# A change to a kernel

A Trainium2 kernel in Tile. Each change is traced through the code before it is run; then its result is given, and at the end why.

## The inputs

From the reference program:

~~~python
kernel_name = 'mk_conv_preact_d1_conv_nchw512_2eafdf'
def setup_inputs(seed: int = 0):
    np.random.seed(seed)
    _w = jnp.asarray
    def _rec_inputs():
        import jax
        import jax.numpy as jnp
        _gk = jax.random.key(seed)
        x = -0.0002928 + 1 * jax.random.normal(jax.random.fold_in(_gk, 1), (8, 512, 32, 32), jnp.float32)
        return x
    x = _rec_inputs()
    def _L0_conv_setup():
        import jax, jax.numpy as jnp
        import numpy as np
        B, C1, C2, N, F, HEADS, E = (8, 512, 512, 2, 32, 4, 0.5)
        C = int(C2 * E)
        HD = C // HEADS
        BN_EPS = 0.001
        def conv2d(x, w, pad):
            return jax.lax.conv_general_dilated(x, w, (1, 1), [(pad, pad), (pad, pad)], dimension_numbers=('NCHW', 'OIHW', 'NCHW'))
        def bn_eval(x, p):
            g, b, m, v = p
            s = (g / jnp.sqrt(v + BN_EPS))[:, None, None]
            return (x - m[:, None, None]) * s + b[:, None, None]
        def cbs(x, w, p, pad):
            return jax.nn.silu(bn_eval(conv2d(x, w, pad), p))
        def bot_attention(x, qkv_w, rw, rh):
            b, c, h, w = x.shape
            hw = h * w
            qkv = conv2d(x, qkv_w, 0).reshape(b, 3, HEADS, HD, hw)
            q, k, v = (qkv[:, 0], qkv[:, 1], qkv[:, 2])
            r = (rw + rh).reshape(1, HEADS, HD, hw)
            logits = jnp.einsum('bhdi,bhdj->bhij', q, k + r) * HD ** (-0.5)
            a = jax.nn.softmax(logits, axis=-1)
            out = jnp.einsum('bhij,bhdj->bhdi', a, v)
            return out.reshape(b, c, h, w)
        key = jax.random.key(seed)
        ks = iter(jax.random.split(key, 32))
        def nrm(shape, s=0.05):
            return jax.random.normal(next(ks), shape, jnp.float32) * s
        def bnp(cc):
            return jnp.stack([1.0 + 0.1 * jax.random.normal(next(ks), (cc,), jnp.float32), 0.1 * jax.random.normal(next(ks), (cc,), jnp.float32), 0.1 * jax.random.normal(next(ks), (cc,), jnp.float32), 0.5 + jax.random.uniform(next(ks), (cc,), jnp.float32)])
        return {'x': jax.random.normal(next(ks), (B, C1, F, F), jnp.float32), 'cv1_w': nrm((2 * C, C1, 1, 1)), 'cv1_bn': bnp(2 * C), 'cv2_w': nrm((C2, (2 + N) * C, 1, 1)), 'cv2_bn': bnp(C2), 'm_cv1_w': nrm((N, C, C, 3, 3)), 'm_cv1_bn': jnp.stack([bnp(C) for _ in range(N)]), 'm_qkv_w': nrm((N, 3 * C, C, 1, 1)), 'm_rw': jax.random.normal(next(ks), (N, 1, HEADS, HD, 1, F), jnp.float32), 'm_rh': jax.random.normal(next(ks), (N, 1, HEADS, HD, F, 1), jnp.float32), 'm_cv2_w': nrm((N, C, C, 1, 1)), 'm_cv2_bn': jnp.stack([bnp(C) for _ in range(N)])}
    _L0_conv_all = _L0_conv_setup()
    _L0_conv_in = {k: v for k, v in _L0_conv_all.items() if k in ('cv1_w', 'cv1_bn', 'cv2_w', 'cv2_bn', 'm_cv1_w', 'm_cv1_bn', 'm_qkv_w', 'm_rw', 'm_rh', 'm_cv2_w', 'm_cv2_bn', )}
    del _L0_conv_all
    return {
        "x": x,
        "L0_conv_cv1_w": _L0_conv_in["cv1_w"],
        "L0_conv_cv1_bn": _L0_conv_in["cv1_bn"],
        "L0_conv_cv2_w": _L0_conv_in["cv2_w"],
        "L0_conv_cv2_bn": _L0_conv_in["cv2_bn"],
        "L0_conv_m_cv1_w": _L0_conv_in["m_cv1_w"],
        "L0_conv_m_cv1_bn": _L0_conv_in["m_cv1_bn"],
        "L0_conv_m_qkv_w": _L0_conv_in["m_qkv_w"],
        "L0_conv_m_rw": _L0_conv_in["m_rw"],
        "L0_conv_m_rh": _L0_conv_in["m_rh"],
        "L0_conv_m_cv2_w": _L0_conv_in["m_cv2_w"],
        "L0_conv_m_cv2_bn": _L0_conv_in["m_cv2_bn"],
    }
~~~

## The kernel

This version passes the check below. Parts that the changes do not touch are left out, as marked.

~~~python
from contextlib import ExitStack
from types import SimpleNamespace
import concourse.bass as bass
import concourse.tile as tile
from concourse import mybir
from concourse._compat import with_exitstack
from concourse.bass import ts
from concourse.masks import make_identity
F32 = mybir.dt.float32
I32 = mybir.dt.int32
AF = mybir.ActivationFunctionType
ALU = mybir.AluOpType
AX = mybir.AxisListType
PSUM = bass.MemoryType.PSUM
PE = mybir.EngineType.PE
P = 128
BN_EPS = 1e-3
GN_EPS = 1e-5
GROUP = 16
HD = 64
SUM_MAX, SUM_MIN = 1e18, 1e-18
@with_exitstack
# ... lines 23 to 38 left out
):
    nc = tc.nc
    B, C1, HW = x.shape
    C2 = out.shape[1]
    N, C = m_cv1_w.shape[:2]
    F = m_rw.shape[2]
    NX = C1 // P
    NM = C // P
    NO = C2 // P
    NJ = HW // P
    HALF = 512
    NH = HW // HALF
    ROWS = HALF // F
    SCALE = HD**-0.5
    NPOS = 6
    NT = F // 4
    const = ctx.enter_context(tc.tile_pool(name="const", bufs=1))
    fast = ctx.enter_context(ExitStack())
    act = fast.enter_context(tc.tile_pool(name="act", bufs=1))
    def load_x(pool, b, c, bufs):
        xt = pool.tile([P, HW], F32, tag="x", name="x", bufs=bufs)
        src = x[b, ts(c, P), :] if isinstance(b, int) else x[bass.ds(b, 1), ts(c, P), :][0]
        nc.sync.dma_start(xt, src)
        return xt
    xs = [load_x(act, 0, c, NX) for c in range(NX)]
    def ring(shape, name):
        return const.tile(shape, F32, tag="u", name=name, bufs=4)
    def load_w1():
        w = ring([P, NX, 2 * C], "w1")
        nc.sync.dma_start(w, cv1_w.rearrange("(k p) o -> p k o", p=P))
        return w
    def load_w2():
        nk = (2 + N) * NM // 2
        ws = [ring([P, nk, C2], f"w2_{i}") for i in range(2)]
        for i, w in enumerate(ws):
            nc.sync.dma_start(w, cv2_w[ts(i, nk * P), :].rearrange("(k p) o -> p k o", p=P))
        return ws
    w1 = load_w1()
    bn_chunks = []
    def bn_slot(src, n):
        at = len(bn_chunks)
        for c in range(n):
            bn_chunks.append(src[ts(c, P), :])
        return at
    bn_cv1 = bn_slot(cv1_bn, NX)
    bn_m1 = [bn_slot(m_cv1_bn[n], NM) for n in range(N)]
    bn_m2 = [bn_slot(m_cv2_bn[n], NM) for n in range(N)]
    bn_cv2 = bn_slot(cv2_bn, NO)
    NBN = len(bn_chunks)
    bnp = const.tile([P, NBN, 4], F32, name="bnp")
    for i, src in enumerate(bn_chunks):
        nc.gpsimd.dma_start(bnp[:, i, :], src)
    qkv_sb = const.tile([P, N, NM, 3 * C], F32, name="qkv_sb")
    m2_sb = const.tile([P, N, NM, C], F32, name="m2_sb")
    rw_sb = const.tile([P, N, NM, F], F32, name="rw_sb")
    rh_sb = const.tile([P, N, NM, F], F32, name="rh_sb")
    def load_bottleneck(n):
        nc.sync.dma_start(qkv_sb[:, n], m_qkv_w[n].rearrange("(k p) o -> p k o", p=P))
        nc.sync.dma_start(rw_sb[:, n], m_rw[n].rearrange("(k p) f -> p k f", p=P))
        nc.sync.dma_start(rh_sb[:, n], m_rh[n].rearrange("(k p) f -> p k f", p=P))
        nc.sync.dma_start(m2_sb[:, n], m_cv2_w[n].rearrange("(k p) o -> p k o", p=P))
    ident = const.tile([P, P], F32, name="ident")
    make_identity(nc, ident)
    ones = const.tile([P, HD], F32, name="ones")
    nc.gpsimd.memset(ones, 1.0)
    gmat = const.tile([P, P // GROUP, GROUP], F32, name="gmat")
# ... lines 105 to 114 left out
    mhalf = const.tile([P, max(NBN, NX)], F32, name="mhalf")
    nc.gpsimd.memset(mhalf, -0.5)
    ypad = []
    for n in range(N + 1):
        yp = const.tile([P, NM, F + 2, F], F32, name=f"ypad{n}")
        for c in range(NM):
            nc.gpsimd.memset(yp[:, c, 0, :], 0.0)
            nc.gpsimd.memset(yp[:, c, F + 1, :], 0.0)
        ypad.append(yp)
    sh = const.tile([P, NBN], F32, name="sh")
    bh = const.tile([P, NBN], F32, name="bh")
    rstd = const.tile([P, NBN], F32, name="rstd")
    nc.vector.tensor_scalar(rstd, bnp[:, :, 3], BN_EPS, None, ALU.add)
    nc.gpsimd.tensor_tensor(rstd, rstd, mhalf[:, :NBN], ALU.pow)
    nc.vector.scalar_tensor_tensor(sh, bnp[:, :, 0], 0.5, rstd, ALU.mult, ALU.mult)
    nc.vector.tensor_tensor(bh, bnp[:, :, 2], sh, ALU.mult)
    nc.vector.scalar_tensor_tensor(bh, bnp[:, :, 1], 0.5, bh, ALU.mult, ALU.subtract)
    for at in bn_m1:
        nc.vector.tensor_scalar(sh[:, at : at + NM], sh[:, at : at + NM], 1 / 24, None, ALU.mult)
    u_dram = [
        [[tc.dram_tile([P, NPOS, 3, P], F32, name=f"u{n}{oc}{k}") for k in range(NM)] for oc in range(NM)]
        for n in range(N)
    ]
    def make_u(n, oc, k):
        raw = act.tile([P, 9, P], F32, tag="pt", name="raw", bufs=3)
        nc.sync.dma_start(raw, m_cv1_w[n, ts(k, P), :, ts(oc, P)])
        g0, g1, g2 = (raw[:, 3 * r : 3 * r + 3, :] for r in range(3))
        u = ring([P, NPOS, 3, P], "u_new")
        tmp = act.tile([P, 3, 3, P], F32, tag="wt", name="u_tmp", bufs=1)
        even, odd, wide = tmp[:, 0], tmp[:, 1], tmp[:, 2]
        nc.scalar.mul(u[:, 0], g0, 6.0)
        nc.scalar.mul(u[:, 5], g2, 24.0)
        nc.scalar.mul(odd, g1, -4.0)
        nc.vector.tensor_tensor(even, g0, g2, ALU.add)
        nc.vector.scalar_tensor_tensor(u[:, 1], even, -4.0, odd, ALU.mult, ALU.add)
        nc.vector.scalar_tensor_tensor(u[:, 2], even, -4.0, odd, ALU.mult, ALU.subtract)
        nc.vector.scalar_tensor_tensor(wide, g2, 4.0, g0, ALU.mult, ALU.add)
        nc.vector.scalar_tensor_tensor(u[:, 3], g1, 2.0, wide, ALU.mult, ALU.add)
        nc.vector.scalar_tensor_tensor(u[:, 4], g1, -2.0, wide, ALU.mult, ALU.add)
        nc.gpsimd.dma_start(u_dram[n][oc][k], u)
        return u
    def load_u(n, oc, k):
        u = ring([P, NPOS, 3, P], "u")
        nc.sync.dma_start(u, u_dram[n][oc][k])
        return u
    NSUM = B * N * NM * NH
    QP = 2 * HALF // P
    sums_all = const.tile([P, NSUM, QP], F32, name="sums_all")
    def img(ap):
        return ap.rearrange("p (h w) -> p h w", w=F)
    def inner(yp, c, half):
        return yp[:, c, 1 + half * ROWS : 1 + (half + 1) * ROWS, :].rearrange("p h w -> p (h w)")
    def stages(act, small, ps_big, ps_av, n_pt):
        def silu_parts(ps, k):
            h = act.tile([P, HALF], F32, tag="h", name="h", bufs=2)
            t = act.tile([P, HALF], F32, tag="t", name="t", bufs=2)
            nc.scalar.activation(h, ps, AF.Identity, scale=sh[:, k : k + 1], bias=bh[:, k : k + 1])
            nc.scalar.activation(t, h, AF.Tanh)
            return h, t
        def silu(dst, ps, k):
            h, t = silu_parts(ps, k)
            nc.vector.scalar_tensor_tensor(dst, t, 1.0, h, ALU.add, ALU.mult)
        def conv1x1(w_of, rhs_of, nk, ks=None, ps=None):
            if ps is None:
                ps = ps_big.tile([P, NH, HALF], F32, tag="big", name="ps")
            for k in range(nk) if ks is None else ks:
                for half in range(NH):
                    nc.tensor.matmul(
                        ps[:, half, :], w_of(k), rhs_of(k, half), start=(k == 0), stop=(k == nk - 1)
                    )
            return ps
        def rows_in(yp, k):
            v = act.tile([P, NPOS, NT, F + 2], F32, tag="pt", name="v_in", bufs=n_pt)
            nc.gpsimd.memset(v[:, :, :, 0:1], 0.0)
            nc.gpsimd.memset(v[:, :, :, F + 1 : F + 2], 0.0)
            tmp = act.tile([P, 3, NT, 2, F], F32, tag="wt", name="w_tmp", bufs=1)
            y = yp[:, k]
            def rows(a, n=1, step=1):
                return bass.AP(
                    tensor=y.tensor, offset=y[:, a : a + 1, :].offset,
                    ap=[y.ap[0], [4 * F, NT], [step * F, n], [1, F]],
                )
            def flat(ap):
                return ap.rearrange("p t a w -> p t (a w)")
            ba, ec, g = tmp[:, 0], tmp[:, 1], tmp[:, 2]
            nc.vector.scalar_tensor_tensor(
                flat(ba), flat(rows(1, 2)), -4.0, flat(rows(3, 2)), ALU.mult, ALU.add
            )
            nc.vector.tensor_tensor(flat(ec), flat(rows(3, 2)), flat(rows(1, 2)), ALU.subtract)
            nc.vector.tensor_tensor(g, rows(0, 2, 5), rows(2, 2), ALU.subtract)
            def to(pos):
                return v[:, pos, :, 1 : F + 1]
            stt, tt = nc.vector.scalar_tensor_tensor, nc.vector.tensor_tensor
            b_, a_, e_, c_, g0, g1 = ba[:, :, 0], ba[:, :, 1], ec[:, :, 0], ec[:, :, 1], g[:, :, 0], g[:, :, 1]
            tt(to(1), a_, b_, ALU.add)
            tt(to(2), a_, b_, ALU.subtract)
            stt(to(3), e_, 2.0, c_, ALU.mult, ALU.add)
            stt(to(4), e_, -2.0, c_, ALU.mult, ALU.add)
            stt(to(0), g0, 4.0, c_, ALU.mult, ALU.add)
            stt(to(5), e_, -4.0, g1, ALU.mult, ALU.add)
            return v
        def rows_out(dst, mid, end):
            m24 = act.tile([P, 2, NT * F], F32, tag="rs", name="m24", bufs=2)
            nc.scalar.copy(m24, mid[:, 1::2, :])
            sd = act.tile([P, 2, 2, NT * F], F32, tag="acc", name="sd", bufs=2)
            nc.vector.tensor_tensor(sd[:, :, 0], mid[:, 0::2, :], m24, ALU.add)
            nc.vector.tensor_tensor(sd[:, :, 1], mid[:, 0::2, :], m24, ALU.subtract)
            s_, d_, big_s, big_d = sd[:, 0, 0], sd[:, 0, 1], sd[:, 1, 0], sd[:, 1, 1]
            ends = act.tile([P, 2, NT * F], F32, tag="rs", name="ends", bufs=2)
            nc.vector.tensor_tensor(ends, end, sd[:, 0], ALU.add)
            def to(r):
                return dst.rearrange("p (t r w) -> p t r w", r=4, w=F)[:, :, r, :]
            def tiles(ap):
                return ap.rearrange("p (t w) -> p t w", w=F)
            stt = nc.vector.scalar_tensor_tensor
            nc.vector.tensor_tensor(to(0), tiles(ends[:, 0]), tiles(big_s), ALU.add)
            stt(to(1), tiles(big_d), 2.0, tiles(d_), ALU.mult, ALU.add)
            stt(to(2), tiles(big_s), 4.0, tiles(s_), ALU.mult, ALU.add)
            stt(to(3), tiles(big_d), 8.0, tiles(ends[:, 1]), ALU.mult, ALU.add)
        def gn_stats(mv, c, xt):
            st = small.tile([P, NH, 6], F32, tag="st", name="st")
            for half in range(NH):
                nc.vector.bn_stats(st[:, half, :], xt[:, ts(half, HALF)])
            nc.vector.bn_aggr(mv[:, c, :], st.rearrange("p a b -> p (a b)"))
        def gn_mean(mv):
            ps = ps_big.tile([P, NX], F32, tag="big", name="gm_ps")
            nc.tensor.matmul(ps, gmat, mv[:, :, 0], start=True, stop=True)
            gm = small.tile([P, NX], F32, tag="gm", name="gm")
            dev = small.tile([P, NX], F32, tag="dev", name="dev")
            nc.vector.tensor_copy(gm, ps)
            nc.vector.tensor_tensor(dev, mv[:, :, 0], gm, ALU.subtract)
            nc.vector.tensor_tensor(dev, dev, dev, ALU.mult)
            nc.vector.tensor_tensor(dev, dev, mv[:, :, 1], ALU.add)
            return gm, dev
        def gn_rstd(dev):
            ps = ps_big.tile([P, NX], F32, tag="big", name="gv_ps")
            nc.tensor.matmul(ps, gmat, dev, start=True, stop=True)
            gr = small.tile([P, NX], F32, tag="gr", name="gr")
            nc.vector.tensor_scalar(gr, ps, GN_EPS, None, ALU.add)
            nc.gpsimd.tensor_tensor(gr, gr, mhalf[:, :NX], ALU.pow)
            return gr
        def group_norm(xts):
            mv = small.tile([P, NX, 2], F32, tag="mv", name="mv", bufs=2)
            def stats(cs):
                for c in cs:
                    gn_stats(mv, c, xts[c])
            def apply(cs, gm, gr):
                for c in cs:
                    last = nc.vector.tensor_scalar(
                        xts[c], xts[c], gm[:, c : c + 1], gr[:, c : c + 1], ALU.subtract, ALU.mult
                    )
                return last
            stats(range(NX // 2))
            yield
            stats(range(NX // 2, NX))
            gm, dev = gn_mean(mv)
            yield
            gr = gn_rstd(dev)
            apply(range(NX // 2), gm, gr)
            yield
            yield apply(range(NX // 2, NX), gm, gr)
        def project(n, z):
            q = act.tile([P, NM, HW], F32, tag="q", name="q")
            kr = act.tile([P, NM, HW], F32, tag="k", name="kr")
            vT = act.tile([P, NJ, C], F32, tag="v", name="vT")
# ... lines 280 to 296 left out
            for j0 in range(0, NJ, per):
                ps = ps_big.tile([P, per, C], F32, tag="big", name="v_ps")
# ... lines 299 to 309 left out
        def attention_fast(n, z, at, behind):
            q, kr, vT = project(n, z)
            ao = act.tile([P, NM, HW], F32, tag="z", name="ao")
            groups = [(c, half) for c in range(NM) for half in range(NH)]
            steps = [(g, j) for g in range(len(groups)) for j in range(NJ)]
            PAIR = 2
            pairs = [steps[i : i + PAIR] for i in range(0, len(steps), PAIR)]
            pts, accs, avs = {}, {}, {}
            def logits(pair):
                g, j0 = pair[0]
                c, half = groups[g]
                pt = act.tile([P, PAIR, 2, HALF], F32, tag="pt", name="pt", bufs=n_pt)
                pts[pair[0]] = pt
                for i, (_, j) in enumerate(pair):
                    ps = ps_big.tile([P, 2, HALF], F32, tag="big", name="l_ps")
# ... lines 325 to 333 left out
                if j0 == 0:
                    accs[g] = act.tile([P, 2, HALF], F32, tag="acc", name="acc", bufs=2)
# ... lines 336 to 339 left out
            def times_v(pair):
# ... lines 341 to 343 left out
                if j0 == 0:
                    avs[g] = ps_av.tile([P, 2, HALF], F32, tag="av", name="av_ps")
# ... lines 346 to 359 left out
            def sums(g):
                ps = ps_big.tile([P, 2, HALF], F32, tag="big", name="s_ps")
# ... lines 362 to 370 left out
                rows = [act.tile([P, HALF], F32, tag=t, name="s_row", bufs=2) for t in ("h", "t")]
# ... lines 372 to 376 left out
            def total(g, s_dram):
                cs = small.tile([P, 2, QP], F32, tag="cs", name="cs", bufs=2)
                nc.sync.dma_start(cs, s_dram.rearrange("k h (i r) -> (h i) k r", r=QP))
                nc.vector.tensor_tensor(sums_all[:, at + g, :], cs[:, 0], cs[:, 1], ALU.add)
                return sums_all[:, at + g, :]
            def spread(g, s_dram):
                rs = act.tile([P, HALF], F32, tag="rs", name="rs", bufs=2)
                rc = small.tile([P, QP], F32, tag="rc", name="rc", bufs=2)
                nc.vector.reciprocal(rc, total(g, s_dram))
                r_dram = tc.dram_tile([2, HALF], F32, name=f"r_dram{at + g}")
                nc.sync.dma_start(r_dram.rearrange("h (i r) -> (h i) r", r=QP), rc)
                for hd in range(2):
                    nc.sync.dma_start(
                        rs[hd * HD : (hd + 1) * HD, :], r_dram[hd : hd + 1, :].to_broadcast([HD, HALF])
                    )
                return rs
            def scale(g, rs):
                c, half = groups[g]
                dst = ao[:, c, ts(half, HALF)]
                nc.vector.tensor_tensor(dst, dst, rs, ALU.mult)
            NQ = NJ // PAIR
# ... lines 398 to 422 left out
            rs = act.tile([P, HALF], F32, tag="rs", name="rs", bufs=2)
# ... lines 424 to 427 left out
        def attention_general(n, z):
            IB = 256
            NIB = HW // IB
            NIC = IB // P
            q, kr, vT = project(n, z)
            ao = act.tile([P, NM, HW], F32, tag="z", name="ao")
            for c in range(NM):
                for ib in range(NIB):
                    sums = small.tile([P, NIC, 2], F32, tag="sums", name="sums")
                    pts = [act.tile([P, NJ, IB], F32, tag="pt", name="gpt", bufs=n_pt) for _ in range(2)]
                    for ic in range(NIC):
                        i0 = ib * IB + ic * P
                        for hd in range(2):
                            r = slice(hd * HD, (hd + 1) * HD)
                            ps = ps_big.tile([P, NH, HALF], F32, tag="big", name="l_ps")
                            for half in range(NH):
                                nc.tensor.matmul(
                                    ps[:, half, :], q[r, c, i0 : i0 + P], kr[r, c, ts(half, HALF)],
                                    start=True, stop=True,
                                )
                            nm = small.tile([P, 1], F32, tag="nm", name="nm")
                            flat = ps.rearrange("p a b -> p (a b)")
                            nc.vector.tensor_reduce(nm, flat, AX.X, ALU.max, negate=True)
                            nc.vector.tensor_scalar(nm, nm, SCALE, None, ALU.mult)
                            e = act.tile([P, HW], F32, tag="e", name="e", bufs=1)
                            nc.scalar.activation(
                                e, flat, AF.Exp, bias=nm, scale=SCALE, accum_out=sums[:, ic, hd : hd + 1]
                            )
                            for g in range(0, NJ, 4):
                                tp = ps_av.tile([P, 4, P], F32, tag="av", name="tp")
                                for j in range(4):
                                    nc.tensor.transpose(tp[:, j, :], e[:, ts(g + j, P)], ident)
                                nc.vector.tensor_copy(pts[hd][:, g : g + 4, ts(ic, P)], tp)
                    ri = small.tile([P, NIC, 2], F32, tag="ri", name="ri")
                    nc.vector.reciprocal(ri, sums)
                    rb = small.tile([P, NIC, 2, HD], F32, tag="rb", name="rb", bufs=2)
                    nc.gpsimd.tensor_copy(rb, ri.unsqueeze(3).to_broadcast([P, NIC, 2, HD]))
                    ps = ps_av.tile([P, 2, IB], F32, tag="av", name="av_ps")
                    for ic in range(NIC):
                        nc.tensor.matmul(
                            ps[:, 1, ts(ic, P)], rb[:, ic].rearrange("p a b -> p (a b)"), ident,
                            start=True, stop=True,
                        )
                    for hd in range(2):
                        for j in range(NJ):
                            o = c * P + hd * HD
                            nc.tensor.matmul(
                                ps[hd * HD : (hd + 1) * HD, 0, :], vT[:, j, o : o + HD], pts[hd][:, j, :],
                                start=(j == 0), stop=(j == NJ - 1),
                            )
                    rs = small.tile([P, IB], F32, tag="rs", name="rs", bufs=2)
                    nc.scalar.copy(rs, ps[:, 1, :])
                    nc.vector.tensor_tensor(ao[:, c, ts(ib, IB)], ps[:, 0, :], rs, ALU.mult)
            return ao
        def cv1(w, xts, y0, y1, ocs):
            for oc in ocs:
                ps = conv1x1(lambda k: w[:, k, ts(oc, P)], lambda k, half: xts[k][:, ts(half, HALF)], NX)
                for half in range(NH):
                    dst = y0[:, oc, ts(half, HALF)] if oc < NM else inner(y1, oc - NM, half)
                    silu(dst, ps[:, half, :], bn_cv1 + oc)
        def conv3x3(n, vs, u_of):
            z = act.tile([P, NM, HW], F32, tag="z", name="z")
            for oc in range(NM):
                us = [u_of(oc, k) for k in range(NM)]
                mid = ps_big.tile([P, 4, NT * F], F32, tag="big", name="c3_mid")
                if oc % 2 == 0:
                    end = ps_av.tile([P, 2, NT * F], F32, tag="av", name="c3_end")
                else:
                    end = ps_big.tile([P, 2, NT * F], F32, tag="big", name="c3_end")
                for pos in (1, 2, 3, 4, 0, 5):
                    dst = mid[:, pos - 1, :] if 0 < pos < 5 else end[:, pos // 5, :]
                    for i in range(NM * 3):
                        k, dx = divmod(i, 3)
                        nc.tensor.matmul(
                            dst, us[k][:, pos, dx, :], vs[k][:, pos, :, dx : dx + F],
                            start=(i == 0), stop=(i == NM * 3 - 1),
                        )
                rows_out(z[:, oc, :], mid, end)
                k = bn_m1[n] + oc
                for half in range(NH):
                    part = z[:, oc, ts(half, HALF)]
                    t = act.tile([P, HALF], F32, tag="t", name="t", bufs=2)
                    nc.scalar.activation(t, part, AF.Tanh, scale=sh[:, k : k + 1], bias=bh[:, k : k + 1])
                    nc.vector.tensor_scalar(
                        part, part, sh[:, k : k + 1], bh[:, k : k + 1], ALU.mult, ALU.add
                    )
                    nc.vector.scalar_tensor_tensor(part, t, 1.0, part, ALU.add, ALU.mult)
            return z
        def m2(n, ao, yi, dst_of):
            pss = [ps_big.tile([P, NH, HALF], F32, tag="big", name="m2_ps") for _ in range(NM)]
            for half in range(NH):
                for oc in range(NM):
                    for k in range(NM):
                        nc.tensor.matmul(
                            pss[oc][:, half, :], m2_sb[:, n, k, ts(oc, P)], ao[:, k, ts(half, HALF)],
                            start=(k == 0), stop=(k == NM - 1),
                        )
            for half in range(NH):
                for oc in range(NM):
                    h, t = silu_parts(pss[oc][:, half, :], bn_m2[n] + oc)
                    nc.vector.scalar_tensor_tensor(t, t, 1.0, h, ALU.add, ALU.mult)
                    last = nc.vector.tensor_tensor(dst_of(oc, half), t, inner(yi, oc, half), ALU.add)
            return last
        def cv2_products(w2, ys, oc, ks, ps=None):
            def cat(k, half):
                part, c = divmod(k, NM)
                if part in (1, 2):
                    return inner(ys[part], c, half)
                return ys[part][:, c, ts(half, HALF)]
            nk = (2 + N) * NM
            return conv1x1(lambda k: w2[2 * k // nk][:, k % (nk // 2), ts(oc, P)], cat, nk, ks, ps)
        def cv2(b, w2, ys, begun=None):
            def rows_of(dram, oc, half):
                if isinstance(b, int):
                    return dram[b, ts(oc, P), ts(half, HALF)]
                return dram[bass.ds(b, 1), ts(oc, P), ts(half, HALF)][0]
            def residual(oc, half):
                t = act.tile([P, HALF], F32, tag="xr", name="x_res", bufs=2)
                nc.gpsimd.dma_start(t, rows_of(x, oc, half))
                return t
            pieces = [(oc, half) for oc in range(NO) for half in range(NH)]
            res = [residual(*pieces[0]), residual(*pieces[1])]
            for i, (oc, half) in enumerate(pieces):
                if half == 0:
                    ks = range((2 + N) * NM)
                    if i == 0 and begun is not None:
                        ps = cv2_products(w2, ys, oc, ks[-NM:], begun)
                    else:
                        ps = cv2_products(w2, ys, oc, ks)
                h, t = silu_parts(ps[:, half, :], bn_cv2 + oc)
                nc.vector.scalar_tensor_tensor(t, t, 1.0, h, ALU.add, ALU.mult)
                nc.vector.tensor_tensor(t, t, res.pop(0), ALU.add)
                q = nc.sync if isinstance(b, int) and i + 2 >= len(pieces) and b == B - 1 else nc.gpsimd
                q.dma_start(rows_of(out, oc, half), t)
                if i + 2 < len(pieces):
                    res.append(residual(*pieces[i + 2]))
        return SimpleNamespace(**locals())
    small = fast.enter_context(tc.tile_pool(name="small", bufs=4))
    ps_big = fast.enter_context(tc.tile_pool(name="ps_big", bufs=3, space=PSUM))
    ps_av = fast.enter_context(tc.tile_pool(name="ps_av", bufs=1, space=PSUM))
    s = stages(act, small, ps_big, ps_av, 3)
    def new_y0():
        return act.tile([P, NM, HW], F32, tag="y0", name="y0", bufs=2)
    Y0S, Y1S = range(NM), range(NM, 2 * NM)
    with tc.issue_after([*s.group_norm(xs)][-1].ins):
        us = {(0, 0): make_u(0, 0, 0), (0, 1): make_u(0, 0, 1), (1, 0): make_u(0, 1, 0)}
    y0 = new_y0()
    s.cv1(w1, xs, y0, ypad[0], [*Y1S, *Y0S])
    vs = [s.rows_in(ypad[0], k) for k in range(NM)]
    load_bottleneck(0)
    nxt = None
    for b in range(B):
        more = b + 1 < B
        get_u = make_u if b == 0 else load_u
        y1, y1n, y2 = ypad[b % 2], ypad[(b + 1) % 2], ypad[N]
        def u_of(n):
            def of(oc, k):
                return us.pop((oc, k)) if (oc, k) in us else get_u(n, oc, k)
            return of
        z = s.conv3x3(0, vs, u_of(0))
        if b == 0:
            load_bottleneck(1)
        if more:
            xs = [load_x(act, b + 1, c, NX) for c in range(NX)]
        norm = s.group_norm(xs) if more else iter(())
        wanted = [(0, 0), (0, 1), (1, 0)]
        def ahead():
            nonlocal w1
            if more and len(wanted) == 3:
                w1 = load_w1()
            next(norm, None)
            if wanted:
                at = wanted.pop(0)
                us[at] = get_u(1, *at)
        def first():
            nonlocal nxt
            if more:
                nxt = new_y0()
                s.cv1(w1, xs, nxt, y1n, Y1S[: NM // 2])
        def second():
            if more:
                s.cv1(w1, xs, nxt, y1n, Y1S[NM // 2 :])
        NG = NM * NH
        ao, check = s.attention_fast(0, z, b * N * NM * NH, {**{g: ahead for g in range(NG)}, NG: first, NG + 1: second})
        last = s.m2(0, ao, y1, lambda oc, half: inner(y2, oc, half))
        if more:
            s.cv1(w1, xs, nxt, y1n, Y0S)
        vs = [s.rows_in(y2, k) for k in range(NM)]
        with tc.issue_after(last.ins):
            check()
        z = s.conv3x3(1, vs, u_of(1))
        w2 = begun = None
        def ahead():
            nonlocal w2
            w2 = load_w2()
            if more:
                for k in range(NM):
                    us[0, k] = load_u(0, 0, k)
        def first():
            nonlocal begun
            begun = s.cv2_products(w2, (y0, y1, y2), 0, range(N * NM))
        def second():
            s.cv2_products(w2, (y0, y1, y2), 0, range(N * NM, (1 + N) * NM), begun)
        ao, check = s.attention_fast(1, z, (b * N + 1) * NM * NH, {1: ahead, NG: first, NG + 1: second})
        ylast = act.tile([P, NM, HW], F32, tag="v", name="ylast")
        last = s.m2(1, ao, y2, lambda oc, half: ylast[:, oc, ts(half, HALF)])
        with tc.issue_after(last.ins):
            check()
            if more:
                vs = [s.rows_in(y1n, k) for k in range(NM)]
        s.cv2(b, w2, (y0, y1, y2, ylast), begun)
        y0 = nxt
    ends = const.tile([P, 2], F32, name="ends")
    flat_sums = sums_all.rearrange("p a b -> p (a b)")
    nc.vector.tensor_reduce(ends[:, 0:1], flat_sums, AX.X, ALU.max)
    nc.vector.tensor_reduce(ends[:, 1:2], flat_sums, AX.X, ALU.min)
    good = const.tile([P, 1], F32, name="good")
    nc.vector.tensor_scalar(ends[:, 0:1], ends[:, 0:1], SUM_MAX, None, ALU.is_lt)
    nc.vector.tensor_scalar(ends[:, 1:2], ends[:, 1:2], SUM_MIN, None, ALU.is_gt)
    nc.vector.tensor_tensor(good, ends[:, 0:1], ends[:, 1:2], ALU.mult)
    g_ps = ps_av.tile([1, 1], F32, tag="av", name="g_ps")
    nc.tensor.matmul(g_ps, good, ones[:, 0:1], start=True, stop=True)
    n_good = const.tile([1, 1], I32, name="n_good")
    nc.vector.tensor_copy(n_good, g_ps)
    fast.close()
    held = nc.values_load(n_good[0:1, 0:1])
    with tc.If(held < P):
        with ExitStack() as gs:
            g_act = gs.enter_context(tc.tile_pool(name="g_act", bufs=1))
            g_small = gs.enter_context(tc.tile_pool(name="g_small", bufs=4))
            g_big = gs.enter_context(tc.tile_pool(name="g_big", bufs=2, space=PSUM))
            g_av = gs.enter_context(tc.tile_pool(name="g_av", bufs=2, space=PSUM))
            g = stages(g_act, g_small, g_big, g_av, 2)
            with tc.For_i(0, B, 1) as b:
                xts = [load_x(g_act, b, c, NX) for c in range(NX)]
                for _ in g.group_norm(xts):
                    pass
                g_y0 = g_act.tile([P, NM, HW], F32, tag="y0", name="y0")
                g.cv1(load_w1(), xts, g_y0, ypad[0], range(2 * NM))
                yi = ypad[0]
                for n in range(N):
                    vs = [g.rows_in(yi, k) for k in range(NM)]
                    ao = g.attention_general(n, g.conv3x3(n, vs, lambda oc, k: load_u(n, oc, k)))
                    if n + 1 < N:
                        g.m2(n, ao, yi, lambda oc, half: inner(ypad[N], oc, half))
                        yi = ypad[N]
                g_last = g_act.tile([P, NM, HW], F32, tag="v", name="ylast")
                g.m2(N - 1, ao, yi, lambda oc, half: g_last[:, oc, ts(half, HALF)])
                g.cv2(b, load_w2(), (g_y0, ypad[0], ypad[N], g_last))
_ORDER = [
    "x", "cv1_w", "cv1_bn", "cv2_w", "cv2_bn", "m_cv1_w", "m_cv1_bn", "m_qkv_w", "m_rw", "m_rh",
# ... lines 679 to 683 left out
    b, c1, f, _ = a["x"].shape
# ... lines 685 to 698 left out
def kernel(**inputs):
    import concourse.bacc as bacc
    from concourse.bass_utils import run_bass_kernel_spmd
    shape = tuple(inputs["x"].shape)
# ... lines 703 to 705 left out
    for name in _ORDER:
        a = laid[name]
        arrays[f"in_{name}_dram"] = a
        args.append(
            nc.dram_tensor(f"in_{name}_dram", a.shape, mybir.dt.from_np(a.dtype), kind="ExternalInput").ap()
        )
    flat = (shape[0], shape[1], shape[2] * shape[3])
    args.append(nc.dram_tensor("out_0_dram", flat, F32, kind="ExternalOutput").ap())
# ... lines 714 to 718 left out
~~~

## The check

Each version is built for the chip and then run in the instruction-level simulator with its race detector on. The run must end, and the outputs must be finite and agree with the reference within bounds. A version can fail by a data race, a semaphore race, a deadlock, NaN or inf, wrong values, a read of memory that it has not written, or a refusal by the build. The simulator fills memory that was never written with NaN and refuses most reads of bytes that still belong to an earlier tile. Tile gives a tile its slot at its first write; tiles of one tag take their slots in the order in which the code first writes them, while other ready work may be reordered; a deadlock over slots is found when the kernel is built.

## Change 1, to the kernel above

~~~diff
--- before.py
+++ after.py
@@ -50,8 +50,9 @@
     NH = HW // HALF
     ROWS = HALF // F
     SCALE = HD**-0.5
-    NPOS = 6
-    NT = F // 4
+    NT, NW = F // 4, F // 2
+    PAIRS = 3
+    NC = 4
     const = ctx.enter_context(tc.tile_pool(name="const", bufs=1))
     fast = ctx.enter_context(ExitStack())
     act = fast.enter_context(tc.tile_pool(name="act", bufs=1))
@@ -62,7 +63,7 @@
         return xt
     xs = [load_x(act, 0, c, NX) for c in range(NX)]
     def ring(shape, name):
-        return const.tile(shape, F32, tag="u", name=name, bufs=4)
+        return const.tile(shape, F32, tag="u", name=name, bufs=5)
     def load_w1():
         w = ring([P, NX, 2 * C], "w1")
         nc.sync.dma_start(w, cv1_w.rearrange("(k p) o -> p k o", p=P))
@@ -130,32 +131,46 @@
     nc.vector.tensor_tensor(bh, bnp[:, :, 2], sh, ALU.mult)
     nc.vector.scalar_tensor_tensor(bh, bnp[:, :, 1], 0.5, bh, ALU.mult, ALU.subtract)
     for at in bn_m1:
-        nc.vector.tensor_scalar(sh[:, at : at + NM], sh[:, at : at + NM], 1 / 24, None, ALU.mult)
+        nc.vector.tensor_scalar(sh[:, at : at + NM], sh[:, at : at + NM], 1 / 48, None, ALU.mult)
     u_dram = [
-        [[tc.dram_tile([P, NPOS, 3, P], F32, name=f"u{n}{oc}{k}") for k in range(NM)] for oc in range(NM)]
+        [[tc.dram_tile([P, NM, 2, NC, P], F32, name=f"u{n}{oc}{i}") for i in range(PAIRS)] for oc in range(NM)]
         for n in range(N)
     ]
-    def make_u(n, oc, k):
+    def new_u(name):
+        return ring([P, NM, 2, NC, P], name)
+    def make_u(n, oc, k, us, tag, bufs=1):
         raw = act.tile([P, 9, P], F32, tag="pt", name="raw", bufs=3)
         nc.sync.dma_start(raw, m_cv1_w[n, ts(k, P), :, ts(oc, P)])
         g0, g1, g2 = (raw[:, 3 * r : 3 * r + 3, :] for r in range(3))
-        u = ring([P, NPOS, 3, P], "u_new")
-        tmp = act.tile([P, 3, 3, P], F32, tag="wt", name="u_tmp", bufs=1)
-        even, odd, wide = tmp[:, 0], tmp[:, 1], tmp[:, 2]
-        nc.scalar.mul(u[:, 0], g0, 6.0)
-        nc.scalar.mul(u[:, 5], g2, 24.0)
-        nc.scalar.mul(odd, g1, -4.0)
-        nc.vector.tensor_tensor(even, g0, g2, ALU.add)
-        nc.vector.scalar_tensor_tensor(u[:, 1], even, -4.0, odd, ALU.mult, ALU.add)
-        nc.vector.scalar_tensor_tensor(u[:, 2], even, -4.0, odd, ALU.mult, ALU.subtract)
-        nc.vector.scalar_tensor_tensor(wide, g2, 4.0, g0, ALU.mult, ALU.add)
-        nc.vector.scalar_tensor_tensor(u[:, 3], g1, 2.0, wide, ALU.mult, ALU.add)
-        nc.vector.scalar_tensor_tensor(u[:, 4], g1, -2.0, wide, ALU.mult, ALU.add)
-        nc.gpsimd.dma_start(u_dram[n][oc][k], u)
-        return u
-    def load_u(n, oc, k):
-        u = ring([P, NPOS, 3, P], "u")
-        nc.sync.dma_start(u, u_dram[n][oc][k])
+        tmp = act.tile([P, 5, 3, P], F32, tag=tag, name="u_tmp", bufs=bufs)
+        both, other, rows = tmp[:, 0], tmp[:, 1], tmp[:, 2:4]
+        stt, tt = nc.vector.scalar_tensor_tensor, nc.vector.tensor_tensor
+        for i in range(PAIRS):
+            if i == 0:
+                nc.scalar.mul(other, g1, -4.0)
+                tt(both, g0, g2, ALU.add)
+                stt(rows[:, 0], both, -4.0, other, ALU.mult, ALU.add)
+                stt(rows[:, 1], both, -4.0, other, ALU.mult, ALU.subtract)
+            elif i == 1:
+                stt(both, g2, 4.0, g0, ALU.mult, ALU.add)
+                stt(rows[:, 0], g1, 2.0, both, ALU.mult, ALU.add)
+                stt(rows[:, 1], g1, -2.0, both, ALU.mult, ALU.add)
+            else:
+                nc.scalar.mul(rows[:, 0], g0, 6.0)
+                nc.scalar.mul(rows[:, 1], g2, 24.0)
+            u = us[i][:, k]
+            c0, c1, c2 = (rows[:, :, c, :] for c in range(3))
+            ends = tmp[:, 4, 0:2, :]
+            tt(ends, c0, c2, ALU.add)
+            tt(u[:, :, 1, :], ends, c1, ALU.add)
+            tt(u[:, :, 2, :], ends, c1, ALU.subtract)
+            nc.scalar.mul(u[:, :, 0, :], c0, 2.0)
+            nc.scalar.mul(u[:, :, 3, :], c2, 2.0)
+            if k == NM - 1:
+                nc.gpsimd.dma_start(u_dram[n][oc][i], us[i])
+    def load_u(n, oc, i):
+        u = new_u("u")
+        nc.sync.dma_start(u, u_dram[n][oc][i])
         return u
     NSUM = B * N * NM * NH
     QP = 2 * HALF // P
@@ -183,54 +198,77 @@
                         ps[:, half, :], w_of(k), rhs_of(k, half), start=(k == 0), stop=(k == nk - 1)
                     )
             return ps
-        def rows_in(yp, k):
-            v = act.tile([P, NPOS, NT, F + 2], F32, tag="pt", name="v_in", bufs=n_pt)
-            nc.gpsimd.memset(v[:, :, :, 0:1], 0.0)
-            nc.gpsimd.memset(v[:, :, :, F + 1 : F + 2], 0.0)
-            tmp = act.tile([P, 3, NT, 2, F], F32, tag="wt", name="w_tmp", bufs=1)
-            y = yp[:, k]
-            def rows(a, n=1, step=1):
-                return bass.AP(
-                    tensor=y.tensor, offset=y[:, a : a + 1, :].offset,
-                    ap=[y.ap[0], [4 * F, NT], [step * F, n], [1, F]],
-                )
-            def flat(ap):
-                return ap.rearrange("p t a w -> p t (a w)")
-            ba, ec, g = tmp[:, 0], tmp[:, 1], tmp[:, 2]
-            nc.vector.scalar_tensor_tensor(
-                flat(ba), flat(rows(1, 2)), -4.0, flat(rows(3, 2)), ALU.mult, ALU.add
-            )
-            nc.vector.tensor_tensor(flat(ec), flat(rows(3, 2)), flat(rows(1, 2)), ALU.subtract)
-            nc.vector.tensor_tensor(g, rows(0, 2, 5), rows(2, 2), ALU.subtract)
-            def to(pos):
-                return v[:, pos, :, 1 : F + 1]
+        def tiles_in(yp):
             stt, tt = nc.vector.scalar_tensor_tensor, nc.vector.tensor_tensor
-            b_, a_, e_, c_, g0, g1 = ba[:, :, 0], ba[:, :, 1], ec[:, :, 0], ec[:, :, 1], g[:, :, 0], g[:, :, 1]
-            tt(to(1), a_, b_, ALU.add)
-            tt(to(2), a_, b_, ALU.subtract)
-            stt(to(3), e_, 2.0, c_, ALU.mult, ALU.add)
-            stt(to(4), e_, -2.0, c_, ALU.mult, ALU.add)
-            stt(to(0), g0, 4.0, c_, ALU.mult, ALU.add)
-            stt(to(5), e_, -4.0, g1, ALU.mult, ALU.add)
-            return v
-        def rows_out(dst, mid, end):
-            m24 = act.tile([P, 2, NT * F], F32, tag="rs", name="m24", bufs=2)
-            nc.scalar.copy(m24, mid[:, 1::2, :])
+            vs, ecs = [], []
+            for i in range(PAIRS):
+                v_all = act.tile([P, NM, 2, NC, NT * NW], F32, tag="pt", name="v_in", bufs=n_pt)
+                for k in range(NM):
+                    y = yp[:, k]
+                    def rows(a, n=1, step=1):
+                        return bass.AP(
+                            tensor=y.tensor, offset=y[:, a : a + 1, :].offset,
+                            ap=[y.ap[0], [4 * F, NT], [step * F, n], [1, F]],
+                        )
+                    def flat(ap):
+                        return ap.rearrange("p t a w -> p t (a w)")
+                    def tmp(tag):
+                        return act.tile([P, NT, 2, F], F32, tag=tag, name="w_tmp", bufs=2)
+                    e = act.tile([P, 2, NT, F + 2], F32, tag="acc", name="w_rows", bufs=2)
+                    nc.gpsimd.memset(e[:, :, :, 0:1], 0.0)
+                    nc.gpsimd.memset(e[:, :, :, F + 1 : F + 2], 0.0)
+                    to = [e[:, r, :, 1 : F + 1] for r in range(2)]
+                    if i == 0:
+                        ba = tmp("rs")
+                        stt(flat(ba), flat(rows(1, 2)), -4.0, flat(rows(3, 2)), ALU.mult, ALU.add)
+                        tt(to[0], ba[:, :, 1], ba[:, :, 0], ALU.add)
+                        tt(to[1], ba[:, :, 1], ba[:, :, 0], ALU.subtract)
+                    elif i == 1:
+                        ec = tmp("wt")
+                        ecs.append(ec)
+                        tt(flat(ec), flat(rows(3, 2)), flat(rows(1, 2)), ALU.subtract)
+                        stt(to[0], ec[:, :, 0], 2.0, ec[:, :, 1], ALU.mult, ALU.add)
+                        stt(to[1], ec[:, :, 0], -2.0, ec[:, :, 1], ALU.mult, ALU.add)
+                    else:
+                        ec, g = ecs[k], tmp("rs")
+                        tt(g, rows(0, 2, 5), rows(2, 2), ALU.subtract)
+                        stt(to[0], g[:, :, 0], 4.0, ec[:, :, 1], ALU.mult, ALU.add)
+                        stt(to[1], ec[:, :, 0], -4.0, g[:, :, 1], ALU.mult, ALU.add)
+                    v = v_all[:, k].rearrange("p r c (t j) -> p r t j c", j=NW)
+                    def pairs_of(a):
+                        return e[:, :, :, a : a + F].rearrange("p r t (j b) -> p r t j b", b=2)
+                    mid = pairs_of(1)
+                    tt(v[..., 1], mid[..., 0], mid[..., 1], ALU.add)
+                    tt(v[..., 2], mid[..., 1], mid[..., 0], ALU.subtract)
+                    tt(v[..., 0::3], pairs_of(0), pairs_of(2), ALU.subtract)
+                vs.append(v_all)
+            return vs
+        def columns_out(r, ps):
+            m2 = act.tile([P, 2, NT * NW], F32, tag="h", name="m2", bufs=2)
+            nc.scalar.copy(m2, ps[:, :, 2, :])
+            nc.vector.tensor_tensor(r[..., 0], ps[:, :, 1, :], m2, ALU.add)
+            nc.vector.tensor_tensor(r[..., 1], ps[:, :, 1, :], m2, ALU.subtract)
+            nc.vector.tensor_tensor(r[..., 0], ps[:, :, 0, :], r[..., 0], ALU.add)
+            nc.vector.scalar_tensor_tensor(r[..., 1], ps[:, :, 3, :], -1.0, r[..., 1], ALU.mult, ALU.add)
+        def rows_out(dst, r12, r34, ends):
             sd = act.tile([P, 2, 2, NT * F], F32, tag="acc", name="sd", bufs=2)
-            nc.vector.tensor_tensor(sd[:, :, 0], mid[:, 0::2, :], m24, ALU.add)
-            nc.vector.tensor_tensor(sd[:, :, 1], mid[:, 0::2, :], m24, ALU.subtract)
             s_, d_, big_s, big_d = sd[:, 0, 0], sd[:, 0, 1], sd[:, 1, 0], sd[:, 1, 1]
-            ends = act.tile([P, 2, NT * F], F32, tag="rs", name="ends", bufs=2)
-            nc.vector.tensor_tensor(ends, end, sd[:, 0], ALU.add)
-            def to(r):
-                return dst.rearrange("p (t r w) -> p t r w", r=4, w=F)[:, :, r, :]
+            stt, tt = nc.vector.scalar_tensor_tensor, nc.vector.tensor_tensor
             def tiles(ap):
                 return ap.rearrange("p (t w) -> p t w", w=F)
-            stt = nc.vector.scalar_tensor_tensor
-            nc.vector.tensor_tensor(to(0), tiles(ends[:, 0]), tiles(big_s), ALU.add)
-            stt(to(1), tiles(big_d), 2.0, tiles(d_), ALU.mult, ALU.add)
-            stt(to(2), tiles(big_s), 4.0, tiles(s_), ALU.mult, ALU.add)
-            stt(to(3), tiles(big_d), 8.0, tiles(ends[:, 1]), ALU.mult, ALU.add)
+            def to(r):
+                return dst.rearrange("p (t r w) -> p r t w", r=4, w=F)[:, r]
+            def first():
+                for i, rr in enumerate((r12, r34)):
+                    tt(sd[:, i, 0], rr[:, 0], rr[:, 1], ALU.add)
+                    tt(sd[:, i, 1], rr[:, 0], rr[:, 1], ALU.subtract)
+                stt(to(1), tiles(big_d), 2.0, tiles(d_), ALU.mult, ALU.add)
+                stt(to(2), tiles(big_s), 4.0, tiles(s_), ALU.mult, ALU.add)
+            def last():
+                tt(ends, ends, sd[:, 0], ALU.add)
+                tt(to(0), tiles(ends[:, 0]), tiles(big_s), ALU.add)
+                stt(to(3), tiles(big_d), 8.0, tiles(ends[:, 1]), ALU.mult, ALU.add)
+            return first, last
         def gn_stats(mv, c, xt):
             st = small.tile([P, NH, 6], F32, tag="st", name="st")
             for half in range(NH):
@@ -488,30 +526,28 @@
         def conv3x3(n, vs, u_of):
             z = act.tile([P, NM, HW], F32, tag="z", name="z")
             for oc in range(NM):
-                us = [u_of(oc, k) for k in range(NM)]
-                mid = ps_big.tile([P, 4, NT * F], F32, tag="big", name="c3_mid")
-                if oc % 2 == 0:
-                    end = ps_av.tile([P, 2, NT * F], F32, tag="av", name="c3_end")
-                else:
-                    end = ps_big.tile([P, 2, NT * F], F32, tag="big", name="c3_end")
-                for pos in (1, 2, 3, 4, 0, 5):
-                    dst = mid[:, pos - 1, :] if 0 < pos < 5 else end[:, pos // 5, :]
-                    for i in range(NM * 3):
-                        k, dx = divmod(i, 3)
-                        nc.tensor.matmul(
-                            dst, us[k][:, pos, dx, :], vs[k][:, pos, :, dx : dx + F],
-                            start=(i == 0), stop=(i == NM * 3 - 1),
-                        )
-                rows_out(z[:, oc, :], mid, end)
-                k = bn_m1[n] + oc
+                us = u_of(oc)
+                r = act.tile([P, 2, 2, NT * NW, 2], F32, tag="acc", name="r_mid", bufs=2)
+                ends = act.tile([P, 2, NT * NW, 2], F32, tag="rs", name="r_ends", bufs=2)
+                rs = (r[:, 0], r[:, 1], ends)
+                flat = [a.rearrange("p r q o -> p r (q o)") for a in rs]
+                first, last = rows_out(z[:, oc, :], *flat)
+                for i in range(PAIRS):
+                    ps = ps_big.tile([P, 2, NC, NT * NW], F32, tag="big", name="c3_ps")
+                    for row in range(2):
+                        for col in range(NC):
+                            for k in range(NM):
+                                nc.tensor.matmul(
+                                    ps[:, row, col, :], us[i][:, k, row, col, :], vs[i][:, k, row, col, :],
+                                    start=(k == 0), stop=(k == NM - 1),
+                                )
+                    columns_out(rs[i], ps)
+                    if i == 1:
+                        first()
+                last()
                 for half in range(NH):
                     part = z[:, oc, ts(half, HALF)]
-                    t = act.tile([P, HALF], F32, tag="t", name="t", bufs=2)
-                    nc.scalar.activation(t, part, AF.Tanh, scale=sh[:, k : k + 1], bias=bh[:, k : k + 1])
-                    nc.vector.tensor_scalar(
-                        part, part, sh[:, k : k + 1], bh[:, k : k + 1], ALU.mult, ALU.add
-                    )
-                    nc.vector.scalar_tensor_tensor(part, t, 1.0, part, ALU.add, ALU.mult)
+                    silu(part, part, bn_m1[n] + oc)
             return z
         def m2(n, ao, yi, dst_of):
             pss = [ps_big.tile([P, NH, HALF], F32, tag="big", name="m2_ps") for _ in range(NM)]
@@ -569,20 +605,27 @@
     def new_y0():
         return act.tile([P, NM, HW], F32, tag="y0", name="y0", bufs=2)
     Y0S, Y1S = range(NM), range(NM, 2 * NM)
+    us = {}
+    def make_all(n, oc):
+        for i in range(PAIRS):
+            us[oc, i] = new_u("u_new")
+        for k in range(NM):
+            make_u(n, oc, k, [us[oc, i] for i in range(PAIRS)], "q")
     with tc.issue_after([*s.group_norm(xs)][-1].ins):
-        us = {(0, 0): make_u(0, 0, 0), (0, 1): make_u(0, 0, 1), (1, 0): make_u(0, 1, 0)}
+        make_all(0, 0)
     y0 = new_y0()
     s.cv1(w1, xs, y0, ypad[0], [*Y1S, *Y0S])
-    vs = [s.rows_in(ypad[0], k) for k in range(NM)]
+    vs = s.tiles_in(ypad[0])
     load_bottleneck(0)
     nxt = None
     for b in range(B):
         more = b + 1 < B
-        get_u = make_u if b == 0 else load_u
         y1, y1n, y2 = ypad[b % 2], ypad[(b + 1) % 2], ypad[N]
         def u_of(n):
-            def of(oc, k):
-                return us.pop((oc, k)) if (oc, k) in us else get_u(n, oc, k)
+            def of(oc):
+                if b == 0 and (oc, 0) not in us:
+                    make_all(n, oc)
+                return [us.pop((oc, i)) if (oc, i) in us else load_u(n, oc, i) for i in range(PAIRS)]
             return of
         z = s.conv3x3(0, vs, u_of(0))
         if b == 0:
@@ -590,15 +633,21 @@
         if more:
             xs = [load_x(act, b + 1, c, NX) for c in range(NX)]
         norm = s.group_norm(xs) if more else iter(())
-        wanted = [(0, 0), (0, 1), (1, 0)]
+        groups = iter(range(NM * NH))
         def ahead():
             nonlocal w1
-            if more and len(wanted) == 3:
-                w1 = load_w1()
+            g = next(groups)
             next(norm, None)
-            if wanted:
-                at = wanted.pop(0)
-                us[at] = get_u(1, *at)
+            if g == 0:
+                if more:
+                    w1 = load_w1()
+                for at in ((0, 0), (0, 1), (0, 2), (1, 0)):
+                    if b > 0:
+                        us[at] = load_u(1, *at)
+                    elif at[0] == 0:
+                        us[at] = new_u("u_new")
+            if b == 0 and g < NM:
+                make_u(1, 0, g, [us[0, i] for i in range(PAIRS)], "y0", 2)
         def first():
             nonlocal nxt
             if more:
@@ -612,7 +661,7 @@
         last = s.m2(0, ao, y1, lambda oc, half: inner(y2, oc, half))
         if more:
             s.cv1(w1, xs, nxt, y1n, Y0S)
-        vs = [s.rows_in(y2, k) for k in range(NM)]
+        vs = s.tiles_in(y2)
         with tc.issue_after(last.ins):
             check()
         z = s.conv3x3(1, vs, u_of(1))
@@ -621,8 +670,8 @@
             nonlocal w2
             w2 = load_w2()
             if more:
-                for k in range(NM):
-                    us[0, k] = load_u(0, 0, k)
+                for i in range(PAIRS):
+                    us[0, i] = load_u(0, 0, i)
         def first():
             nonlocal begun
             begun = s.cv2_products(w2, (y0, y1, y2), 0, range(N * NM))
@@ -634,7 +683,7 @@
         with tc.issue_after(last.ins):
             check()
             if more:
-                vs = [s.rows_in(y1n, k) for k in range(NM)]
+                vs = s.tiles_in(y1n)
         s.cv2(b, w2, (y0, y1, y2, ylast), begun)
         y0 = nxt
     ends = const.tile([P, 2], F32, name="ends")
@@ -657,7 +706,7 @@
             g_small = gs.enter_context(tc.tile_pool(name="g_small", bufs=4))
             g_big = gs.enter_context(tc.tile_pool(name="g_big", bufs=2, space=PSUM))
             g_av = gs.enter_context(tc.tile_pool(name="g_av", bufs=2, space=PSUM))
-            g = stages(g_act, g_small, g_big, g_av, 2)
+            g = stages(g_act, g_small, g_big, g_av, 3)
             with tc.For_i(0, B, 1) as b:
                 xts = [load_x(g_act, b, c, NX) for c in range(NX)]
                 for _ in g.group_norm(xts):
@@ -666,8 +715,8 @@
                 g.cv1(load_w1(), xts, g_y0, ypad[0], range(2 * NM))
                 yi = ypad[0]
                 for n in range(N):
-                    vs = [g.rows_in(yi, k) for k in range(NM)]
-                    ao = g.attention_general(n, g.conv3x3(n, vs, lambda oc, k: load_u(n, oc, k)))
+                    z = g.conv3x3(n, g.tiles_in(yi), lambda oc: [load_u(n, oc, i) for i in range(PAIRS)])
+                    ao = g.attention_general(n, z)
                     if n + 1 < N:
                         g.m2(n, ao, yi, lambda oc, half: inner(ypad[N], oc, half))
                         yi = ypad[N]
~~~

### Trace

**1. The diff, hunk by hunk.** With HW=1024, C=256 and F=32: NX=4, NM=2, NT=8, NW=16, NC=4, PAIRS=3.
- Constants: NPOS goes, and NW, PAIRS and NC come.
- `ring`: tag "u" goes from 4 to 5 slots.
- Batch-norm fold: 1/24 becomes 1/48.
- `u_dram`, `new_u`, `make_u`, `load_u`: one tile per row pair, [P,2,2,4,128]. `raw` is in tag "pt", `u_tmp` in tag "q" or "y0".
- `rows_in` becomes `tiles_in`: three `v_in` tiles in "pt", `w_rows` in "acc", `w_tmp` in "rs" and "wt".
- `columns_out` and the new `rows_out` use tags "h", "acc" and "rs".
- `conv3x3`: `c3_ps` in "big", `r_mid` in "acc", `r_ends` in "rs"; `silu` is called in place.
- Driver: `make_all`, `u_of`, `ahead` and the loads are indexed by pair.
- General path: n_pt goes from 2 to 3, and the calls are rewritten.

**2. Is the column transform right?** For tile j the inputs are d0..d3 = e[2j..2j+3]. `pairs_of(1)` yields d1, d2, so v1=d1+d2 and v2=d2-d1. `v[..., 0::3]` receives d0-d2 and d1-d3. The weights are 2c0, c0+c1+c2, c0-c1+c2 and 2c2. `columns_out` forms p0+p1+p2 and p1-p2-p3. The first gives 2(d0c0+d1c1+d2c2) and the second 2(d1c0+d2c1+d3c2). The factor 2 is what 1/48 absorbs.

**3. Is the row transform kept?** Pair 0 is old positions 1 and 2, pair 1 is 3 and 4, and pair 2 is 0 and 5 with factors 6 and 24. The inputs for pair 2 are 4(y0-y2)+(y4-y2) and -4(y3-y1)+(y5-y3), as before. In `rows_out`, `sd[:, 0]` is (s, d), and `ends` gains it, so rows 0 to 3 agree with the old formulas. `silu(part, part, ...)` computes h, then tanh(h), then (t+1)h, equal to the removed three operations.

**4. PSUM.** `c3_ps` holds 2x4x128 fp32 = 4 KiB, two banks, so "big" takes 6 banks and "av" 2. Each row fills one bank with four column groups. The loop over k is innermost, so a group ends before the next `start` clears the bank's bits. By the PSUM page of the Trainium skill only bits are cleared, not data, so finished columns survive. Each DVE instruction in `columns_out` has a single PSUM tensor input.

**5. SBUF space.** Visible act tags in bytes: x 16384, y0 16384, pt 24576, wt 4096, h 4096, t 4096, rs 4096, acc 8192, z, q, k and v 4x8192=32768, xr 4096. These sum to 118784. Visible const: u 5x8192=40960, ypad 26112, qkv 12288, m2 4096, rw and rh 1024, sums_all 2048, and about 1900 for the rest, near 88420. Small tiles add about 900. The total is about 208100 of about 212800 bytes. The net growth is +4 KiB for the ring and -2 KiB for "wt". The left-out lines prevent an exact total; nothing printed exceeds the limit.

**6. Are the new operand patterns legal?** The write `v[..., 0::3]` has shape 2x8x16x2. In memory t and j are contiguous, leaving r, 128 and c: three free dimensions. The e operands merge j and b. Each fits in three free dimensions if patterns are merged, and in four even if they are not. How the builder merges them is not visible, so this remains a small doubt.

**7. Does the "u" ring have room?** During setup: w1, then three `u_new`, so four of five slots. In conv3x3(0), b=0, oc=1 three more are wanted. w1 is free after cv1, and oc=0's tiles are free after its matmuls. Five slots cope with this.

**8. Does the "pt" ring have room?** `v_in` has `bufs=n_pt` with n_pt=3 in the fast stages, and `raw` has `tag="pt", ... bufs=3`. They share three slots. By hand:
- Setup, `make_all(0, 0)`: raw k=0 and raw k=1 are each written by DMA, read, and released.
- `vs = s.tiles_in(ypad[0])`: v_in 0, 1 and 2 are written. All three slots are now held.
- `s.conv3x3(0, vs, u_of(0))`, oc=0: `us` holds (0,0), (0,1) and (0,2), so they are popped. The matmuls read vs[0], vs[1] and vs[2], but this is not their last use.
- oc=1: `us = u_of(oc)` runs first. Is (1,0) in `us`? Only `make_all(0, 0)` has filled it, so `if b == 0 and (oc, 0) not in us` is true and `make_all(0, 1)` runs.
- `make_u(0, 1, 0, ...)` first writes a new `raw` in tag "pt", which needs a slot.

Which slot can be released? v_in 0 is last read by oc=1's matmuls `vs[i][:, k, row, col, :]` at i=0, v_in 1 at i=1, and v_in 2 at i=2.

**9. Can reordering get around it?** The oc=1, i=0 matmuls read `us[0]`, written by `make_u(0, 1, k, ...)` from `g0`, `g1` and `g2`, which are views of `raw`. So raw needs the release of a v_in, that release needs oc=1's matmuls, those need u, and u needs raw. This is a closed cycle. Raw cannot take its slot ahead of v_in, because tiles of one tag are first written in code order and v_in 0 to 2 come earlier. The old code held only two `v_in` tiles, one per k, and left the third slot for `raw`; packing by pair consumes that slot.

**10. Other places.** In `ahead` with b=0, g=0 and 1, `raw` comes after conv3x3(0) has released vs and rotates with attention's `pt` tiles. But conv3x3(1) at b=0 meets the same cycle: only (0, i) of n=1 are made ahead, so oc=1 calls `make_all(1, 1)` while `tiles_in(y2)` holds all three slots. For b>0 `load_u` needs no "pt" slot. The general path uses `load_u` only, so its three v_in tiles fit n_pt=3. "acc" has two slots for `r_mid` and `sd`; oc=1's `r_mid` waits for a release that needs nothing later. "wt" has two slots for the two `ec` tiles, both read at i=2 before any next use.

**11. Weighing.** The arithmetic and the PSUM groups hold. The space sum and the merged pattern are small doubts. The slot cycle in tag "pt" at batch 0, n=0, oc=1 depends on printed lines alone and is present in every schedule. The expected result is that the build finds a deadlock when allocating slots, before any value is computed.

Verdict before the run: it deadlocks (chance of passing: 3 in 100).

### Result

The version deadlocked.

~~~text
DeadlockException: Deadlock detected!
Tile x_res_2364 (needed by I-2365, InstDMACopy from kernel.py::582) is waiting for a slot of tag 'xr' of pool 'act' (bufs=2); all of that tag's slots are held by x_res_2349, x_res_2351.
Tile x_2665 (needed by I-2666, InstDMACopy from kernel.py::62) is waiting for a slot of tag 'x' (without tag= or offset=, a tile's tag is its name) of pool 'act' (bufs=4); all of that tag's slots are held by x_639, x_641, x_643, x_645.
Tile raw_487 (needed by I-488, InstDMACopy from kernel.py::143) is waiting for a slot of tag 'pt' of pool 'act' (bufs=3); all of that tag's slots are held by v_in_325, v_in_346, v_in_367.
If the tiles on a line above must be live at the same time, raise bufs= for their tag or give some of them another tag.
  line 763, in kernel: with tile.TileContext(nc) as tc:
~~~

## Trying a fix

Steps 8 and 9 found this fault: `raw_487` at line 143 waits for tag 'pt', whose three slots `v_in_325`, `v_in_346` and `v_in_367` hold. Step 10's second case, `make_all(1, 1)`, needs the same cure. The 'xr' and 'x' lines are likely knock-on waits.

~~~diff
--- before.py
+++ after.py
@@ -139,6 +139,6 @@
     def new_u(name):
         return ring([P, NM, 2, NC, P], name)
-    def make_u(n, oc, k, us, tag, bufs=1):
-        raw = act.tile([P, 9, P], F32, tag="pt", name="raw", bufs=3)
+    def make_u(n, oc, k, us, raw_tag, raw_bufs, tag, bufs):
+        raw = act.tile([P, 9, P], F32, tag=raw_tag, name="raw", bufs=raw_bufs)
         nc.sync.dma_start(raw, m_cv1_w[n, ts(k, P), :, ts(oc, P)])
         g0, g1, g2 = (raw[:, 3 * r : 3 * r + 3, :] for r in range(3))
@@ -611,5 +611,5 @@
             us[oc, i] = new_u("u_new")
         for k in range(NM):
-            make_u(n, oc, k, [us[oc, i] for i in range(PAIRS)], "q")
+            make_u(n, oc, k, [us[oc, i] for i in range(PAIRS)], "k", 1, "q", 1)
     with tc.issue_after([*s.group_norm(xs)][-1].ins):
         make_all(0, 0)
@@ -648,5 +648,5 @@
                         us[at] = new_u("u_new")
             if b == 0 and g < NM:
-                make_u(1, 0, g, [us[0, i] for i in range(PAIRS)], "y0", 2)
+                make_u(1, 0, g, [us[0, i] for i in range(PAIRS)], "pt", 3, "y0", 2)
         def first():
             nonlocal nxt
~~~

Every `make_all` runs at setup or inside `conv3x3`, when no `kr` is live, so `raw` can rotate through tag "k" while three `v_in` tiles keep "pt". Its 4608 bytes fit the 8192 of `kr`, so no space is added. The `ahead` calls keep "pt", since `kr` is live there and the `v_in` tiles are released. The remaining risk is a fault that the deadlock hid, in the merged access patterns, total space or left-out attention lines. Chance of passing: 82 in 100.

The patched version passed the check.

The pass confirms that moving `raw` to tag "k" clears the deadlock, at `make_all(0, 1)` and at `make_all(1, 1)` alike, and that no hidden fault stops the check. The patched version was not run on a chip. The patch cures the fault and keeps the whole change. It gives up an overlap: within `make_all` the second `raw` waits until the first has been read. The printed lines show no further place to mend.

## Why change 1 failed

The deciding rule comes from the check's description: a slot is given at a tile's first write, and tiles of one tag are first written in code order, so `raw` cannot overtake the `v_in` tiles written before it. Before the change `rows_in` made two `v_in` tiles, one per k, which left the third slot of "pt" for `raw`.

On a chip. The build stops while the instructions are being ordered, so no program exists and nothing reaches a chip.

The trace in hindsight. Steps 8 and 9 decided it and hold. Step 10's second place, `make_all(1, 1)` in the second `conv3x3` of batch 0, was not reported separately; the patched version removes it with the same change of tag. The pass also settles the doubts of steps 5 and 6 as far as build and simulator go: the space fits, since the patch adds no slot, and the pattern of `v[..., 0::3]` is accepted. The outputs agree with the reference, as the algebra of steps 2 and 3 predicts. Step 5's exact total still rests on left-out lines.

To carry over. When a change regroups tiles so that more of one tag stay live across a loop, count the live ones against `bufs`, then look for any tile of the same tag first written inside that loop whose result the loop's remaining readers need.
